# Reordering the schedule of the first four tiles and the batch-1 projections and scores across the tensor, scalar, vector and GpSimd queues

A Trainium2 kernel in raw Bass, reviewed for correctness before it was run.

## The reference

~~~python
import numpy as np
import jax
import jax.numpy as jnp
def _softmax(x, axis=-1):
    return jax.nn.softmax(x, axis=axis)
def _gelu(x):
    return jax.nn.gelu(x, approximate=True)
def _silu(x):
    return jax.nn.silu(x)
def _sigmoid(x):
    return jax.nn.sigmoid(x)
def _layernorm(x, axis=-1, eps=1e-05):
    m = jnp.mean(x, axis=axis, keepdims=True)
    v = jnp.var(x, axis=axis, keepdims=True)
    return (x - m) / jnp.sqrt(v + eps)
def _scatter_add(tgt, idx, src, axis=0):
    return tgt.at[idx].add(src)
def _segment_sum(src, seg, n):
    return jax.ops.segment_sum(src, seg, n)
kernel_name = 'mk_flamingo_gated_d1_seqx_r4_60addc'
def setup_inputs(seed: int=0):
    np.random.seed(seed)
    _w = jnp.asarray
    def _rec_inputs():
        import jax
        import jax.numpy as jnp
        _rk = jax.random.key(seed)
        x = 0.5 + 0.2887 * jax.random.normal(jax.random.fold_in(_rk, 1), (4, 512, 512), jnp.float32)
        _lenS = 512 - jax.random.randint(jax.random.fold_in(_rk, 7), (4,), 0, max(1, 512 // 4) + 1, jnp.int32)
        _lenS2 = 512 - jax.random.randint(jax.random.fold_in(_rk, 8), (4,), 0, max(1, 512 // 4) + 1, jnp.int32)
        _ctx_512P = jax.random.normal(jax.random.fold_in(_rk, 11), (4, 16, 128), jnp.float32)
        _ctx_512c = jax.random.dirichlet(jax.random.fold_in(_rk, 511), 0.3 * jnp.ones((16,), jnp.float32), (4, 512))
        _ctx_512t = jnp.einsum('bsk,bkd->bsd', _ctx_512c, _ctx_512P)
        _ctx_512t = _ctx_512t * jax.lax.rsqrt(jnp.mean(jnp.square(_ctx_512t)) + 1e-12) * 0.953939
        ctx_512 = 7.22013e-05 + 1.00017 * (_ctx_512t + 0.3 * jax.random.normal(jax.random.fold_in(_rk, 611), (4, 512, 128), jnp.float32))
        _validS = jnp.arange(512)[None, :] < _lenS[:, None]
        _validS2 = jnp.arange(512)[None, :] < _lenS2[:, None]
        _causal = jnp.tril(jnp.ones((512, 512), dtype=bool))
        mask_SxS2_bk1 = jnp.broadcast_to(_validS2[0:1, :], (512, 512))
        mask_BxS2_bf0 = jnp.logical_not(jnp.ones((4, 512), dtype=bool))
        _g = jax.random.normal(jax.random.fold_in(_rk, 9001), (2, 1), jnp.float32)
        _g = jnp.sign(_g) * jnp.maximum(jnp.abs(_g), 1.0) + (_g == 0) * 1.0
        g_xattn = _g[0]
        g_ffn = _g[1]
        return (x, ctx_512, mask_SxS2_bk1, mask_BxS2_bf0, g_xattn, g_ffn)
    x, ctx_512, mask_SxS2_bk1, mask_BxS2_bf0, g_xattn, g_ffn = _rec_inputs()
    def _L0_xattn_setup():
        import jax, jax.numpy as jnp
        import numpy as np
        B, S, H = (8, 512, 128)
        key = jax.random.key(seed)
        kq, kk, kqc, kwq, kwk = jax.random.split(key, 5)
        q = jax.random.normal(kq, (B, S, H), dtype=jnp.float32)
        k = jax.random.normal(kk, (B, S, H), dtype=jnp.float32)
        qc_score = jax.random.uniform(kqc, (B, S, S), dtype=jnp.float32)
        attn_mask = jnp.triu(jnp.ones((S, S), dtype=bool), k=1)
        key_padding_mask = jnp.zeros((B, S), dtype=bool)
        scale = 1.0 / np.sqrt(H)
        Wq = jax.random.normal(kwq, (H, H), dtype=jnp.float32) * scale
        Wk = jax.random.normal(kwk, (H, H), dtype=jnp.float32) * scale
        bq = jnp.zeros((H,), dtype=jnp.float32)
        bk = jnp.zeros((H,), dtype=jnp.float32)
        return {'q': q, 'k': k, 'attn_mask': attn_mask, 'key_padding_mask': key_padding_mask, 'qc_score': qc_score, 'Wq': Wq, 'bq': bq, 'Wk': Wk, 'bk': bk}
    _L0_xattn_all = _L0_xattn_setup()
    _L0_xattn_in = {k: v for k, v in _L0_xattn_all.items() if k in ('Wq', 'bq', 'Wk', 'bk')}
    del _L0_xattn_all
    def _L0_ffn_setup():
        import jax, jax.numpy as jnp
        import numpy as np
        EPS = 1e-05
        def _quant_weight(w):
            scale = jnp.mean(jnp.abs(w)) + EPS
            wq = jnp.clip(jnp.round(w / scale), -1.0, 1.0)
            return (wq, scale)
        def _quant_act(x):
            s = jnp.max(jnp.abs(x), axis=-1, keepdims=True) / 127.0 + EPS
            xq = jnp.clip(jnp.round(x / s), -128.0, 127.0)
            return (xq, s)
        def _qlinear(x, w):
            wq, ws = _quant_weight(w)
            xq, xs = _quant_act(x)
            y = jnp.einsum('bsi,oi->bso', xq, wq)
            return y * xs * ws
        key = jax.random.key(seed)
        k1, k2, k3, k4 = jax.random.split(key, 4)
        H, I = (512, 2048)
        x = jax.random.normal(k1, (4, 1024, H), dtype=jnp.float32)
        w_gate = jax.random.normal(k2, (I, H), dtype=jnp.float32) * (1.0 / np.sqrt(H))
        w_up = jax.random.normal(k3, (I, H), dtype=jnp.float32) * (1.0 / np.sqrt(H))
        w_down = jax.random.normal(k4, (H, I), dtype=jnp.float32) * (1.0 / np.sqrt(I))
        return {'x': x, 'w_gate': w_gate, 'w_up': w_up, 'w_down': w_down}
    _L0_ffn_all = _L0_ffn_setup()
    _L0_ffn_in = {k: v for k, v in _L0_ffn_all.items() if k in ('w_gate', 'w_up', 'w_down')}
    del _L0_ffn_all
    return {'x': x, 'ctx_512': ctx_512, 'mask_SxS2_bk1': mask_SxS2_bk1, 'mask_BxS2_bf0': mask_BxS2_bf0, 'g_xattn': g_xattn, 'g_ffn': g_ffn, 'L0_xattn_Wq': _L0_xattn_in['Wq'], 'L0_xattn_bq': _L0_xattn_in['bq'], 'L0_xattn_Wk': _L0_xattn_in['Wk'], 'L0_xattn_bk': _L0_xattn_in['bk'], 'L0_ffn_w_gate': _L0_ffn_in['w_gate'], 'L0_ffn_w_up': _L0_ffn_in['w_up'], 'L0_ffn_w_down': _L0_ffn_in['w_down']}
def reference(x, ctx_512, mask_SxS2_bk1, mask_BxS2_bf0, g_xattn, g_ffn, L0_xattn_Wq, L0_xattn_bq, L0_xattn_Wk, L0_xattn_bk, L0_ffn_w_gate, L0_ffn_w_up, L0_ffn_w_down):
    import jax
    import jax.numpy as jnp
    def _L0_xattn_ref(q, k, attn_mask, key_padding_mask, qc_score, Wq, bq, Wk, bk):
        import jax, jax.numpy as jnp
        import numpy as np
        B, S, H = (8, 512, 128)
        qp = jnp.einsum('bsh,oh->bso', q, Wq) + bq
        kp = jnp.einsum('bth,oh->bto', k, Wk) + bk
        scaling = jnp.asarray(float(H) ** (-0.5), dtype=qp.dtype)
        scores = jnp.einsum('bsh,bth->bst', qp, kp) * scaling
        scores = scores * qc_score
        mask = attn_mask[None, :, :] | key_padding_mask[:, None, :]
        scores = jnp.where(mask, -jnp.inf, scores)
        return jax.nn.softmax(scores, axis=-1)
    def _L0_ffn_ref(x, w_gate, w_up, w_down):
        import jax, jax.numpy as jnp
        import numpy as np
        EPS = 1e-05
        def _quant_weight(w):
            scale = jnp.mean(jnp.abs(w)) + EPS
            wq = jnp.clip(jnp.round(w / scale), -1.0, 1.0)
            return (wq, scale)
        def _quant_act(x):
            s = jnp.max(jnp.abs(x), axis=-1, keepdims=True) / 127.0 + EPS
            xq = jnp.clip(jnp.round(x / s), -128.0, 127.0)
            return (xq, s)
        def _qlinear(x, w):
            wq, ws = _quant_weight(w)
            xq, xs = _quant_act(x)
            y = jnp.einsum('bsi,oi->bso', xq, wq)
            return y * xs * ws
        gate = jax.nn.silu(_qlinear(x, w_gate))
        up = _qlinear(x, w_up)
        return _qlinear(gate * up, w_down)
    x = x + jnp.tanh(g_xattn[0]) * _L0_xattn_ref(ctx_512, ctx_512, mask_SxS2_bk1, mask_BxS2_bf0, _layernorm(x, axis=-1), L0_xattn_Wq, L0_xattn_bq, L0_xattn_Wk, L0_xattn_bk)
    x = x + jnp.tanh(g_ffn[0]) * _L0_ffn_ref(_layernorm(x, axis=-1), L0_ffn_w_gate, L0_ffn_w_up, L0_ffn_w_down)
    return x
_drawn_inputs = setup_inputs
def setup_inputs(seed=0):
    import zlib
    import numpy as np
    out = dict(_drawn_inputs(seed))
    spreads = {'L0_xattn_bq': (0.0, 0.793), 'L0_xattn_bk': (0.0, 2.0)}
    factors = {}
    for name, (base, spread) in spreads.items():
        noise = np.random.default_rng([zlib.crc32(name.encode()), seed]).standard_normal(out[name].shape)
        drawn = base * np.exp(spread * noise) if base else spread * noise
        out[name] = jnp.asarray(drawn.astype(out[name].dtype))
    for name, factor in factors.items():
        out[name] = (out[name] * factor).astype(out[name].dtype)
    return out
~~~

## The kernel before

This version passed the check below.

Parts that the change does not touch are left out, as marked.

~~~python
from contextlib import ExitStack
import numpy as np
import concourse.bass as bass
from concourse import mybir
F32 = mybir.dt.float32
F16 = mybir.dt.float16
BF16 = mybir.dt.bfloat16
U8 = mybir.dt.uint8
ALU = mybir.AluOpType
ACT = mybir.ActivationFunctionType
AX = mybir.AxisListType
P = 128
B, S, D = 4, 512, 512
H = 128
I = 2048
TILES = S // P
T = B * TILES
KD = D // P
KI = I // P
NC = I // 512
CH = KD * 512
NH = 4
WARM = 8
EPS_LN = 1e-5
EPS_Q = 1e-5
QMAX = 127.0
LOW = 1536.0
ROUND = 1.5 * 2.0 ** 23
MAGIC = ROUND + float(0x6600)
MASKED = -1.5e35
NEG = -3.4028234663852886e38
SCALING = float(H) ** -0.5
GROUPS = [(0, 2), (2, 4), (4, 8), (8, 12), (12, 16)]
# ... lines 34 to 37 left out
def flamingo_block(nc, x, ctxT, attn_mask, pad_mask, gains, wqT, wkT, biases, w_gate, w_up, w_down, out):
    stack = ExitStack()
    with stack:
        def sb(name, shape, dt=F32):
            return stack.enter_context(nc.sbuf_tensor(name, shape, dt))
        def pb(name, shape, dt=F32):
            return stack.enter_context(nc.psum_tensor(name, shape, dt))
        def sem(name):
            return stack.enter_context(nc.semaphore(name))
        stage_a = sb("stage_a", [P, NC, CH])
        stage_b = sb("stage_b", [P, NC, CH])
        gate_w = sb("gate_w", [P, NC, KD, 512], BF16)
        up_w = sb("up_w", [P, NC, KD, 512], BF16)
        down_w = sb("down_w", [P, NC, KD, 512], BF16)
        abs_part = sb("abs_part", [P, 3, NC])
        wscale = sb("wscale", [P, 3])
        winv = sb("winv", [P, 3])
# ... lines 55 to 115 left out
        pD = pb("pD", [P, 512])
        pA = pb("pA", [P, 512])
        pT16 = [p[:, :].bitcast(F16).rearrange("p (k t) -> p k t", t=P) for p in pT]
        pA16 = pA[:, :].bitcast(F16).rearrange("p (k t) -> p k t", t=P)
        first_banks = [pA, pT[0], pT[1], pU[0]]
        x23 = stage_b[:, 0:2, :].rearrange("p n (j d) -> p (n j) d", d=D)
        def xt(t):
# ... lines 123 to 129 left out
        x_loaded = [sem(f"x_loaded{g}") for g in range(len(GROUPS))]
        w_loaded = [sem(f"w_loaded{n}") for n in range(3 * NC)]
        stored = sem("stored")
        consts = sem("consts")
# ... lines 134 to 139 left out
        wsum_done = sem("wsum_done")
        wsum_read = sem("wsum_read")
        wscale_done = sem("wscale_done")
        winv_done = sem("winv_done")
# ... lines 144 to 152 left out
        q_ready = sem("q_ready")
        k_ready = sem("k_ready")
        stats1_part = sem("stats1_part")
        stats1_done = sem("stats1_done")
# ... lines 157 to 159 left out
        score_done = sem("score_done")
        scored = sem("scored")
        masked = sem("masked")
        negb_ready = sem("negb_ready")
# ... lines 164 to 187 left out
        xT_done = sem("xT_done")
        xqT_ready = sem("xqT_ready")
        gate_done = sem("gate_done")
        up_done = sem("up_done")
# ... lines 192 to 205 left out
        HQ_BY = ["AP" if t < TILES else "VA" if t % TILES == 1 or t == T - 1 else "AA" for t in range(T)]
# ... lines 207 to 211 left out
        ABS_BY = ["AAAA", "AVAA", "AAAA"]
        ROUND_BY = ["PPPV", "PVPP", "PPPP"]
        SIGN_BY = ["VAVA", "VVAA", "AAAA"]
# ... lines 215 to 219 left out
        def count(table, who, m, n):
            return "".join(table)[:NC * m + n + 1].count(who)
        block = stack.enter_context(nc.Block())
        @block.sync
        def _(sp):
# ... lines 225 to 236 left out
            def load_w(m, n):
                if m == 2:
                    wait_ternary(sp, 0, n)
                sp.dma_start(stages[m][:, n, :], w_dram[m][n]).then_inc(w_loaded[NC * m + n], 16)
            def store(t):
                sp.wait_ge(final_ready, t + 1)
# ... lines 243 to 252 left out
            load_w(0, 3)
            for n in range(NC):
                load_w(1, n)
            load_ctx(1)
            load_x(2)
            for n in range(NC):
                load_w(2, n)
            load_ctx(2)
# ... lines 261 to 267 left out
        def _(pool):
# ... lines 269 to 271 left out
            def attn_mask_bias(j0, j1):
                pool.tensor_scalar(attn_bias[:, j0:j1, :], attn_u8[:, j0 * S:j1 * S].rearrange("p (j t) -> p j t", t=S),
                                   MASKED, 1.0, ALU.mult, ALU.mult).then_inc(bias_made, 1)
            def mask(t):
                b, j = divmod(t, TILES)
                if t >= 2:
# ... lines 278 to 344 left out
                part = hid[:, t % NH, h * 1024:(h + 1) * 1024]
                pool.tensor_scalar(part, part, inv2[:, t:t + 1], MAGIC, ALU.mult, ALU.add).then_inc(hq_pool, 1)
            pool.memset(ones[:, :], 1.0).then_inc(consts, 1)
            pool.memset(round_c[:, :], ROUND).then_inc(consts, 1)
            pool.memset(nround_c[:, :], -ROUND).then_inc(consts, 1)
            pool.memset(magic_c[:, :], MAGIC).then_inc(consts, 1)
            pool.memset(halves[:, 0:1], 0.5).then_inc(consts, 1)
            pool.memset(halves[:, 1:2], -0.5).then_inc(consts, 1)
            pool.memset(ident32[:, :], 0.0).then_inc(ident_made, 1)
            pool.wait_ge(ident_made, 1)
            pool.affine_select(out=ident32[:, :], in_=ident32[:, :], compare_op=ALU.not_equal, fill=1.0,
                               base=0, pattern=[[-1, P]], channel_multiplier=1).then_inc(ident_made, 1)
            pool.wait_ge(ident_made, 2)
            pool.tensor_copy(ident[:, :], ident32[:, :]).then_inc(ident_made, 1)
            pool.wait_ge(consts, 6)
            pool.wait_ge(mask_loaded, 32)
            pad_mask_bias(0, 1)
            attn_mask_bias(0, 2)
            rstd(0)
            pool.wait_ge(bias_made, 2)
            mask(0)
            mask(1)
            attn_mask_bias(2, 4)
            pad_mask_bias(1, 4)
            pool.wait_ge(bias_made, 4)
            mask(2)
            mask(3)
            rstd(1)
            std2(0)
            weight_round(0, 0)
            weight_round(0, 1)
            gate_scales(0)
            weight_round(0, 2)
            mask(4)
            mask(5)
            std2(1)
            weight_round(1, 0)
            weight_round(1, 2)
            weight_round(1, 3)
            gate_scales(1)
            up_scales(0)
            up_scales(1)
            rstd(2)
            mask(6)
            for n in range(NC):
                weight_round(2, n)
            mask(7)
            scale_out(0)
            quantise_hidden(0, 1)
            scale_out(1)
            quantise_hidden(1, 1)
            residual1(4)
            residual1(5)
            scale_out(2)
            quantise_hidden(2, 1)
            centre(4)
            centre(5)
            std2(2)
            residual1(6)
            residual1(7)
            quantise_x(4)
            quantise_x(5)
            gate_scales(2)
            up_scales(2)
            centre(6)
            centre(7)
            std2(3)
            scale_out(3)
            quantise_hidden(3, 1)
            quantise_x(6)
            quantise_x(7)
            gate_scales(3)
            up_scales(3)
            rstd(3)
            mask(8)
            mask(9)
            for t in range(TILES, T):
                s, b = t % TILES, t // TILES
                a = TILES * (b + 1)
                p = a // 2
                more = b + 1 < B
                if s == 0 and b >= 2:
                    quantise_x(t + 2)
                    quantise_x(t + 3)
                    gate_scales(t // 2 + 1)
                    up_scales(t // 2 + 1)
                if more:
                    if s == 0:
                        mask(a + 2)
                    if s == 1:
                        mask(a + 3)
                    if s == 2:
                        residual1(a)
# ... lines 438 to 443 left out
                    if s == 3:
# ... lines 445 to 451 left out
                        if b + 2 < B:
                            rstd(b + 3)
                            mask(a + 4)
                            mask(a + 5)
                scale_out(t)
        @block.scalar
        def _(act):
            def weight_abs(m, n):
                act.wait_ge(w_loaded[NC * m + n], 16)
                act.activation(ternary[m][:, n, :, :].rearrange("p k n -> p (k n)"), stages[m][:, n, :], ACT.Abs,
                               accum_out=abs_part[:, m, n:n + 1]).then_inc(abs_act, 1)
            def weight_sign(m, n):
                if ROUND_BY[m][n] == "P":
                    act.wait_ge(w_round_pool, count(ROUND_BY, "P", m, n))
                else:
                    act.wait_ge(w_round_dve, count(ROUND_BY, "V", m, n))
                act.activation(ternary[m][:, n, :, :].rearrange("p k n -> p (k n)"), stages[m][:, n, :], ACT.Sign,
                               bias=nround_c[:, :]).then_inc(w_ready_act, 1)
            def q_copy(b):
                act.wait_ge(q_done, b + 1)
                if b >= 2:
                    act.wait_ge(score_done, TILES * (b - 1))
                act.activation(qT[:, b % 2, :], pA[:, :], ACT.Identity, scale=SCALING, bias=bqs[:, :])\
                    .then_inc(q_ready, 1)
            def k_copy(b):
                act.wait_ge(k_done, b + 1)
                act.activation(kT[:, b % 2, :], pA[:, :], ACT.Identity, bias=bias_s[:, 1:2]).then_inc(k_ready, 1)
            def exp(t):
                act.wait_ge(negb_ready, group_of(t) + 1)
# ... lines 481 to 486 left out
            def quantise_x(t):
                act.wait_ge(ninv1_ready, t // 2 + 1)
                act.activation(probs[:, t % TILES, :], probs[:, t % TILES, :], ACT.Identity,
                               scale=ninv1[:, t:t + 1], bias=magic_c[:, :]).then_inc(xq_act, 1)
            def silu(t, n):
                c = NC * t + n
                if n == 0:
                    if t % 2 == 0:
                        act.wait_ge(act_g_ready, t // 2 + 1)
                    if t >= NH:
                        act.wait_ge(hidT_done, 2 * (t - NH) + 2)
                    if t == NH - 1:
                        act.wait_ge(bias_made, 4)
                act.wait_ge(gate_done, c + 1)
                act.activation(hid[:, t % NH, n * 512:(n + 1) * 512], pG[n % 2][:, :], ACT.Silu,
                               scale=act_g[:, t:t + 1]).then_inc(silu_done, 1)
            def quantise_hidden(t, h):
                act.wait_ge(inv2_ready, t + 1)
                part = hid[:, t % NH, h * 1024:(h + 1) * 1024]
                act.activation(part, part, ACT.Identity, scale=inv2[:, t:t + 1], bias=magic_c[:, :])\
                    .then_inc(hq_act, 1)
            def copy_hiddenT(t, h):
                act.wait_ge(hidT_done, 2 * t + h + 1)
                if t:
                    act.wait_ge(down_half, 2 * (t - 1) + h + 1)
                act.activation(hidT[:, 8 * h:8 * h + 8, :], pT16[h], ACT.Copy, bias=-LOW).then_inc(hidT_ready, 1)
            act.dma_start(wq_s[:, :], wqT).then_inc(wq_loaded, 16)
            act.dma_start(bias_s[:, :], biases).then_inc(bias_loaded, 16)
            act.dma_start(wk_s[:, :], wkT).then_inc(wk_loaded, 16)
            act.dma_start(tanh_raw[:, :], gains.broadcast_to([P, 2])).then_inc(gains_loaded, 16)
            act.wait_ge(gains_loaded, 16)
            act.activation(tanh_g[:, :], tanh_raw[:, :], ACT.Tanh).then_inc(tanh_done, 1)
            act.wait_ge(bqs_done, 1)
            q_copy(0)
            k_copy(0)
            weight_abs(0, 0)
            weight_abs(0, 1)
            exp(0)
            exp(1)
            weight_abs(0, 2)
            weight_abs(0, 3)
            centre(0)
            centre(1)
            exp(2)
            exp(3)
            act.wait_ge(consts, 6)
            weight_abs(1, 0)
            quantise_x(0)
            quantise_x(1)
            weight_sign(0, 1)
            weight_abs(1, 2)
            weight_abs(1, 3)
            silu(0, 0)
            silu(0, 1)
            weight_sign(0, 3)
            centre(2)
            centre(3)
            silu(0, 2)
            silu(0, 3)
            quantise_x(2)
            quantise_x(3)
            weight_sign(1, 2)
            silu(1, 0)
            silu(1, 1)
            weight_abs(2, 0)
            silu(1, 2)
            silu(1, 3)
            weight_abs(2, 1)
            weight_sign(1, 3)
            q_copy(1)
            weight_abs(2, 2)
            k_copy(1)
            weight_abs(2, 3)
            for n in range(NC):
                silu(2, n)
            quantise_hidden(0, 0)
            for n in range(NC):
                silu(3, n)
                weight_sign(2, n)
            copy_hiddenT(0, 0)
            copy_hiddenT(0, 1)
            quantise_hidden(1, 0)
            copy_hiddenT(1, 0)
            copy_hiddenT(1, 1)
            for t in range(TILES, 2 * TILES):
                exp(t)
            quantise_hidden(2, 0)
            q_copy(2)
            copy_hiddenT(2, 0)
            k_copy(2)
            quantise_hidden(3, 0)
            for t in range(TILES, T):
                s, b = t % TILES, t // TILES
                a = TILES * (b + 1)
                more = b + 1 < B
                silu(t, 0)
                copy_hiddenT(t - 2, 1)
                if s == 3 and b + 2 < B:
                    q_copy(b + 2)
                silu(t, 1)
                if t > TILES and HQ_BY[t - 1][0] == "A":
                    quantise_hidden(t - 1, 0)
                if s == 3 and b + 2 < B:
                    k_copy(b + 2)
                silu(t, 2)
                if t > TILES:
                    quantise_hidden(t - 1, 1)
                silu(t, 3)
                copy_hiddenT(t - 1, 0)
                if s == 1 and more:
                    for j in range(TILES):
                        exp(a + j)
            copy_hiddenT(T - 2, 1)
            quantise_hidden(T - 1, 1)
            for h in range(2):
                copy_hiddenT(T - 1, h)
        @block.tensor
        def _(pe):
            def weight_sum(m):
                pe.wait_ge(abs_act, count(ABS_BY, "A", m, NC - 1))
                if "V" in ABS_BY[m]:
                    pe.wait_ge(abs_dve, count(ABS_BY, "V", m, NC - 1))
                if m:
                    pe.wait_ge(wsum_read, m)
                pe.matmul(pD[:, 0:NC], ones[:, :], abs_part[:, m, :], start=True, stop=True)\
                  .then_inc(wsum_done, 1)
            def project_q(b):
                pe.wait_ge(ctx_loaded[b], 16)
                pe.matmul(pA[:, :], wq_s[:, :], ctx_s[:, b % 2, :], start=True, stop=True).then_inc(q_done, 1)
            def project_k(b):
                pe.wait_ge(q_ready, b + 1)
                pe.matmul(pA[:, :], wk_s[:, :], ctx_s[:, b % 2, :], start=True, stop=True).then_inc(k_done, 1)
            def score(t, bank):
                b, j = divmod(t, TILES)
                pe.matmul(bank[:, :], qT[:, b % 2, j * P:(j + 1) * P], kT[:, b % 2, :], start=True, stop=True)\
                  .then_inc(score_done, 1)
            def transpose_x(p):
# ... lines 624 to 632 left out
                ins.then_inc(xT_done, 1)
            def gate(t, n):
                c = NC * t + n
                if n == 0 and t % 2 == 0:
                    pe.wait_ge(xqT_ready, t // 2 + 1)
                if t == 0:
                    wait_ternary(pe, 0, n)
# ... lines 640 to 644 left out
                ins.then_inc(gate_done, 1)
            def up(t, n):
                c = NC * t + n
                if t == 0:
                    wait_ternary(pe, 1, n)
# ... lines 650 to 655 left out
            def transpose_hidden(t, h):
                halves16 = hid[:, t % NH, :].bitcast(F16).rearrange("p (c two) -> p c two", two=2)
                if HQ_BY[t][h] == "A":
                    pe.wait_ge(hq_act, hq_count("A", t, h))
                elif HQ_BY[t][h] == "V":
                    pe.wait_ge(hq_dve, hq_count("V", t, h))
                else:
                    pe.wait_ge(hq_pool, hq_count("P", t, h))
                if t:
                    pe.wait_ge(hidT_ready, 2 * t + h - 1)
                for k in range(8):
                    c0 = (8 * h + k) * P
                    ins = pe.transpose(pT16[h][:, k, :], halves16[:, c0:c0 + P, 0], ident[:, :])
                ins.then_inc(hidT_done, 1)
            def down(t, quarter):
                if t == 0:
                    wait_ternary(pe, 2, quarter)
                elif quarter == 0:
                    pe.wait_ge(final_ready, t)
                if quarter % 2 == 0:
                    pe.wait_ge(hidT_ready, 2 * t + quarter // 2 + 1)
                for k in range(4 * quarter, 4 * quarter + 4):
                    ins = pe.matmul(pD[:, :], hidT[:, k, :], down_w[:, k // KD, k % KD, :],
                                    start=k == 0, stop=k == KI - 1)
                if quarter % 2 == 1:
                    ins.then_inc(down_half, 1)
            pe.wait_ge(consts, 1)
            for _ in range(WARM):
                pe.matmul(pU[1][:, 0:P], ones[:, :], ones[:, :], start=True, stop=True)
            pe.wait_ge(wq_loaded, 16)
            project_q(0)
            pe.wait_ge(wk_loaded, 16)
            project_k(0)
            pe.wait_ge(k_ready, 1)
            for t in range(TILES):
                score(t, first_banks[t])
            pe.wait_ge(consts, 6)
            pe.wait_ge(ident_made, 3)
            pe.wait_ge(scored, 1)
            weight_sum(0)
            transpose_x(0)
            gate(0, 0)
            gate(0, 1)
            weight_sum(1)
            gate(0, 2)
            gate(0, 3)
            pe.wait_ge(xqT_ready, 1)
            transpose_x(1)
            for n in range(NC):
                gate(1, n)
                up(0, n)
            pe.wait_ge(xqT_ready, 2)
            project_q(1)
            gate(2, 0)
            up(1, 0)
            project_k(1)
            gate(2, 1)
            up(1, 1)
            weight_sum(2)
            pe.wait_ge(k_ready, 2)
            score(4, pA)
            gate(2, 2)
            up(1, 2)
            gate(2, 3)
            up(1, 3)
            pe.wait_ge(scored, 5)
            score(5, pA)
            gate(3, 0)
            up(2, 0)
            transpose_hidden(0, 0)
            gate(3, 1)
            up(2, 1)
            pe.wait_ge(scored, 6)
            score(6, pA)
            transpose_hidden(0, 1)
            gate(3, 2)
            up(2, 2)
            gate(3, 3)
            up(2, 3)
            pe.wait_ge(scored, 7)
            score(7, pA)
            up(3, 0)
            up(3, 1)
            transpose_hidden(1, 0)
            pe.wait_ge(wsum_read, 3)
            down(0, 0)
            down(0, 1)
            up(3, 2)
            down(0, 2)
            transpose_hidden(1, 1)
            down(0, 3)
            up(3, 3)
            pe.wait_ge(scored, 2 * TILES)
            project_q(2)
            down(1, 0)
            down(1, 1)
            project_k(2)
            transpose_hidden(2, 0)
            down(1, 2)
            down(1, 3)
            pe.wait_ge(k_ready, 3)
            transpose_x(2)
            transpose_hidden(2, 1)
            pe.wait_ge(xqT_ready, 3)
            transpose_x(3)
            for t in range(TILES, T):
                s, b = t % TILES, t // TILES
                a = TILES * (b + 1)
                p = a // 2
                more = b + 1 < B
                if s == 2 and more:
                    gate(t, 0)
                    up(t, 0)
                    down(t - 2, 0)
                    down(t - 2, 1)
                    gate(t, 1)
                    up(t, 1)
                    down(t - 2, 2)
                    down(t - 2, 3)
                    gate(t, 2)
                    up(t, 2)
                    transpose_hidden(t - 1, 0)
                    gate(t, 3)
                    up(t, 3)
                    transpose_hidden(t - 1, 1)
                    continue
                gate(t, 0)
                up(t, 0)
                if s == 0 and more:
                    pe.wait_ge(k_ready, b + 2)
                    pe.wait_ge(xqT_ready, 2 * b + (1 if b >= 2 else 2))
                    score(a, pA)
                if s == 1 and more:
                    pe.wait_ge(scored, a + 2)
                    score(a + 2, pA)
                if s == 3 and b + 2 < B:
                    pe.wait_ge(scored, a + TILES)
                    project_q(b + 2)
                down(t - 2, 0)
                gate(t, 1)
                up(t, 1)
                if s == 0 and b >= 2:
                    if more:
                        pe.wait_ge(scored, a + 1)
                    transpose_x(t // 2 + 1)
                if s == 3 and b + 2 < B:
                    project_k(b + 2)
                down(t - 2, 1)
                gate(t, 2)
                up(t, 2)
                if s == 0 and more:
                    pe.wait_ge(scored, a + 1)
                    pe.wait_ge(xqT_ready, 2 * b + 2)
                    score(a + 1, pA)
                if s == 1 and more:
                    pe.wait_ge(scored, a + 3)
                    score(a + 3, pA)
                transpose_hidden(t - 1, 0)
                down(t - 2, 2)
                gate(t, 3)
                up(t, 3)
                transpose_hidden(t - 1, 1)
                if s == 3 and more:
                    if b + 2 < B:
                        pe.wait_ge(k_ready, b + 3)
                    else:
                        pe.wait_ge(scored, a + TILES)
                    transpose_x(p)
                down(t - 2, 3)
            for q in range(4):
                down(T - 2, q)
            for h in range(2):
                transpose_hidden(T - 1, h)
            for q in range(4):
                down(T - 1, q)
        @block.vector
        def _(dve):
            def stats1(t0, t1):
# ... lines 834 to 836 left out
                for t in range(t0, t1):
                    dve.wait_ge(stats1_part, t + 1)
                    dve.bn_aggr(mv1[:, t, :], st1[:, t, :]).then_inc(stats1_done, 1)
            def score(t, bank):
                dve.wait_ge(score_done, t + 1)
                dve.wait_ge(stats1_done, t + 1)
                if t >= TILES:
                    dve.wait_ge(xT_done, (t - TILES) // 2 + 1)
                dve.scalar_tensor_tensor(probs[:, t % TILES, :], xt(t), mv1[:, t, 0:1], bank[:, :],
                                         ALU.subtract, ALU.mult).then_inc(scored, 1)
                dve.wait_ge(scored, t + 1)
                dve.wait_ge(mask_ready, t + 1)
                dve.tensor_tensor_reduce(probs[:, t % TILES, :], probs[:, t % TILES, :], mask_bias[:, t % 2, :],
                                         1.0, NEG, ALU.add, ALU.max, mx[:, t:t + 1]).then_inc(masked, 1)
            def exp_bias(g):
                t0, t1 = GROUPS[g]
                dve.wait_ge(masked, t1)
                dve.wait_ge(rstd1_ready, g + 1)
                dve.scalar_tensor_tensor(negb[:, t0:t1], mx[:, t0:t1], -1.0, rstd1[:, t0:t1], ALU.mult, ALU.mult)\
                   .then_inc(negb_ready, 1)
            def gate_sums(g):
                t0, t1 = GROUPS[g]
                dve.wait_ge(exp_done, t1)
# ... lines 860 to 866 left out
            def residual1(t):
                dve.wait_ge(rgate_ready, group_of(t) + 1)
                dve.scalar_tensor_tensor(xt(t), probs[:, t % TILES, :], rgate[:, t:t + 1], xt(t),
                                         ALU.mult, ALU.add).then_inc(x2_dve, 1)
            def stats2(t):
                if t < TILES:
                    dve.wait_ge(x2_dve, t + 1)
# ... lines 874 to 885 left out
            def inverse_x(p):
# ... lines 887 to 894 left out
                dve.tensor_scalar(ninv1[:, t0:t1], rec1[:, t0:t1], -QMAX, None, ALU.mult).then_inc(ninv1_ready, 1)
            def reciprocal_scale(p):
                t0, t1 = pair(p)
                dve.wait_ge(act_e_ready, p + 1)
                dve.reciprocal(rec_e[:, t0:t1], act_e[:, t0:t1]).then_inc(rec_e_done, 1)
            def copy_xT(p):
                b = p // 2
                dve.wait_ge(xT_done, p + 1)
                if b >= 2:
                    dve.wait_ge(up_done, NC * (TILES * (b - 2) + 2 * (p % 2) + 2))
                dve.tensor_scalar(xqT[:, b % 2, 2 * (p % 2):2 * (p % 2) + 2, :, :].rearrange("p j k t -> p (j k) t"),
                                  pA16, -LOW, None, ALU.add).then_inc(xqT_ready, 1)
            def product(t, n):
                c = NC * t + n
                dve.wait_ge(up_done, c + 1)
                dve.wait_ge(silu_done, c + 1)
                part = hid[:, t % NH, n * 512:(n + 1) * 512]
                dve.tensor_tensor(part, pU[n % 2][:, :], part, ALU.mult).then_inc(prod_done, 1)
            def absmax_hidden(t, h):
                dve.wait_ge(prod_done, NC * t + 2 * h + 2)
                dve.tensor_reduce(am2[:, t, h:h + 1], hid[:, t % NH, h * 1024:(h + 1) * 1024], AX.X, ALU.max,
                                  apply_absolute_value=True).then_inc(am2_part, 1)
# ... lines 917 to 925 left out
            def quantise_hidden(t, h):
                dve.wait_ge(inv2_ready, t + 1)
                part = hid[:, t % NH, h * 1024:(h + 1) * 1024]
                dve.tensor_scalar(part, part, inv2[:, t:t + 1], MAGIC, ALU.mult, ALU.add).then_inc(hq_dve, 1)
            def residual2(t):
                dve.wait_ge(down_half, 2 * t + 2)
                dve.wait_ge(oscale_ready, t + 1)
                dve.scalar_tensor_tensor(xt(t), pD[:, :], out_scale[:, t:t + 1], xt(t), ALU.mult, ALU.add)\
                   .then_inc(final_ready, 1)
            def weight_abs(m, n):
                dve.wait_ge(w_loaded[NC * m + n], 16)
                dve.tensor_reduce(abs_part[:, m, n:n + 1], stages[m][:, n, :], AX.X, ALU.add,
                                  apply_absolute_value=True).then_inc(abs_dve, 1)
            def weight_scale(m):
                dve.wait_ge(wsum_done, m + 1)
                dve.tensor_reduce(wsum[:, m:m + 1], pD[:, 0:NC], AX.X, ALU.add).then_inc(wsum_read, 1)
                dve.wait_ge(wsum_read, m + 1)
                dve.tensor_scalar(wscale[:, m:m + 1], wsum[:, m:m + 1], 1.0 / (D * I), EPS_Q, ALU.mult, ALU.add)\
                   .then_inc(wscale_done, 1)
# ... lines 945 to 961 left out
                    dve.wait_ge(w_round_dve, count(ROUND_BY, "V", m, n))
                dve.tensor_scalar(chunk, stages[m][:, n, :], ROUND, 1.0, ALU.subtract, ALU.min).then_inc(w_upper, 1)
                dve.wait_ge(w_upper, count(SIGN_BY, "V", m, n))
                dve.tensor_scalar(chunk, chunk, -1.0, None, ALU.max).then_inc(w_ready_dve, 1)
            dve.wait_ge(bias_loaded, 16)
            dve.tensor_scalar(bqs[:, :], bias_s[:, 0:1], SCALING, None, ALU.mult).then_inc(bqs_done, 1)
            stats1(0, 2)
            score(0, first_banks[0])
            score(1, first_banks[1])
            exp_bias(0)
            stats1(2, 4)
            score(2, first_banks[2])
            dve.wait_ge(tanh_done, 1)
            gate_sums(0)
            residual1(0)
            residual1(1)
            stats2(0)
            stats2(1)
            score(3, first_banks[3])
            exp_bias(1)
            absmax_x(0)
            absmax_x(1)
            inverse_x(0)
            weight_scale(0)
            weight_round(0, 3)
            weight_ternary(0, 0)
            gate_sums(1)
            copy_xT(0)
            residual1(2)
            residual1(3)
            stats2(2)
            stats2(3)
            weight_abs(1, 1)
            weight_ternary(0, 2)
            weight_scale(1)
            absmax_x(2)
            absmax_x(3)
            inverse_x(1)
            weight_round(1, 1)
            weight_ternary(1, 0)
            weight_ternary(1, 1)
            copy_xT(1)
            stats1(4, 8)
            reciprocal_scale(0)
            reciprocal_scale(1)
            product(0, 0)
            product(0, 1)
            absmax_hidden(0, 0)
            product(0, 2)
            product(0, 3)
            absmax_hidden(0, 1)
            inverse_hidden(0)
            product(1, 0)
            product(1, 1)
            weight_scale(2)
            absmax_hidden(1, 0)
            score(4, pA)
            product(1, 2)
            product(1, 3)
            absmax_hidden(1, 1)
            inverse_hidden(1)
            score(5, pA)
            product(2, 0)
            product(2, 1)
            absmax_hidden(2, 0)
            score(6, pA)
            product(2, 2)
            product(2, 3)
            absmax_hidden(2, 1)
            inverse_hidden(2)
            score(7, pA)
            exp_bias(2)
            product(3, 0)
            product(3, 1)
            absmax_hidden(3, 0)
            product(3, 2)
            gate_sums(2)
            residual2(0)
            product(3, 3)
            absmax_hidden(3, 1)
            inverse_hidden(3)
            stats2(4)
            stats2(5)
            residual2(1)
            absmax_x(4)
            absmax_x(5)
            inverse_x(2)
            stats2(6)
            stats2(7)
            copy_xT(2)
            reciprocal_scale(2)
            absmax_x(6)
            absmax_x(7)
            inverse_x(3)
            copy_xT(3)
            reciprocal_scale(3)
            stats1(8, 12)
            for t in range(TILES, T):
                s, b = t % TILES, t // TILES
                a = TILES * (b + 1)
                p = a // 2
                g = b + 2
                more = b + 1 < B
                if t > TILES:
                    residual2(t - 3)
                product(t, 0)
                if t > TILES and HQ_BY[t - 1][0] == "V":
                    quantise_hidden(t - 1, 0)
                if more:
                    if s == 0:
                        score(a, pA)
                    if s == 1:
                        score(a + 2, pA)
                    if s == 3:
                        absmax_x(a)
                        absmax_x(a + 1)
                        inverse_x(p)
                if s == 2 and more:
                    gate_sums(g)
                product(t, 1)
                absmax_hidden(t, 0)
                if s == 0 and b >= 2:
                    copy_xT(t // 2 + 1)
                    reciprocal_scale(t // 2 + 1)
                product(t, 2)
                if more:
                    if s == 0:
                        score(a + 1, pA)
                    if s == 1:
                        score(a + 3, pA)
                        exp_bias(g)
                    if s == 2:
                        stats2(a)
                        stats2(a + 1)
                    if s == 3:
                        stats2(a + 2)
                        stats2(a + 3)
                product(t, 3)
                absmax_hidden(t, 1)
                inverse_hidden(t)
                if s == 3 and more:
                    copy_xT(p)
                    reciprocal_scale(p)
                    absmax_x(a + 2)
                    absmax_x(a + 3)
# ... lines 1107 to 1110 left out
            for t in range(T - 3, T):
                residual2(t)
_TRANSPOSED = ("ctx_512", "L0_xattn_Wq", "L0_xattn_Wk", "L0_ffn_w_gate", "L0_ffn_w_up", "L0_ffn_w_down")
def _laid_out(inputs):
# ... lines 1115 to 1117 left out
    for name in ("L0_ffn_w_gate", "L0_ffn_w_up"):
        a[name] = a[name].reshape(KD, P, NC, 512).transpose(2, 1, 0, 3).reshape(NC, P, CH)
    a["L0_ffn_w_down"] = a["L0_ffn_w_down"].reshape(NC, KD, P, 512).transpose(0, 2, 1, 3).reshape(NC, P, CH)
    a["mask_SxS2_bk1"] = a["mask_SxS2_bk1"].reshape(TILES, P, S).transpose(1, 0, 2).reshape(P, TILES * S)
    a["mask_BxS2_bf0"] = a["mask_BxS2_bf0"].reshape(1, B * S)
# ... lines 1123 to 1125 left out
_INS = ["x", "ctx_512", "mask_SxS2_bk1", "mask_BxS2_bf0", "gains", "L0_xattn_Wq", "L0_xattn_Wk", "biases",
        "L0_ffn_w_gate", "L0_ffn_w_up", "L0_ffn_w_down"]
def kernel(**inputs):
# ... lines 1129 to 1133 left out
    for name in _INS:
        a = np.ascontiguousarray(laid[name])
        arrays[f"in_{name}"] = a
        args.append(nc.dram_tensor(f"in_{name}", a.shape, mybir.dt.from_np(a.dtype), kind="ExternalInput").ap())
    out = nc.dram_tensor("out", (B, S, D), F32, kind="ExternalOutput").ap()
# ... lines 1139 to 1142 left out
~~~

## The change

The change pulls the batch-1 query and key projections and score tiles 4 to 7 forward among the gate and up matmuls of tiles 0 to 2. Hidden-state transposes and the first down projections are spread between the remaining gate and up matmuls to keep the tensor engine dense. The ACT, DVE and Pool queues are rearranged to match: copies, sign passes, masks, softmax work and residuals move to where their inputs should be ready. The arithmetic is unchanged; only the order within each engine's queue differs.

~~~diff
--- before.py
+++ after.py
@@ -385,11 +385,11 @@
             up_scales(0)
             up_scales(1)
             rstd(2)
             mask(6)
+            mask(7)
             for n in range(NC):
                 weight_round(2, n)
-            mask(7)
             scale_out(0)
             quantise_hidden(0, 1)
             scale_out(1)
             quantise_hidden(1, 1)
@@ -537,41 +537,46 @@
             weight_abs(1, 2)
             weight_abs(1, 3)
             silu(0, 0)
             silu(0, 1)
+            q_copy(1)
             weight_sign(0, 3)
             centre(2)
             centre(3)
             silu(0, 2)
             silu(0, 3)
+            k_copy(1)
             quantise_x(2)
             quantise_x(3)
             weight_sign(1, 2)
             silu(1, 0)
             silu(1, 1)
             weight_abs(2, 0)
             silu(1, 2)
             silu(1, 3)
+            weight_sign(1, 3)
             weight_abs(2, 1)
-            weight_sign(1, 3)
-            q_copy(1)
             weight_abs(2, 2)
-            k_copy(1)
             weight_abs(2, 3)
             for n in range(NC):
                 silu(2, n)
             quantise_hidden(0, 0)
-            for n in range(NC):
-                silu(3, n)
-                weight_sign(2, n)
+            silu(3, 0)
             copy_hiddenT(0, 0)
+            weight_sign(2, 0)
+            silu(3, 1)
+            weight_sign(2, 1)
+            silu(3, 2)
             copy_hiddenT(0, 1)
+            weight_sign(2, 2)
+            silu(3, 3)
             quantise_hidden(1, 0)
-            copy_hiddenT(1, 0)
-            copy_hiddenT(1, 1)
+            weight_sign(2, 3)
             for t in range(TILES, 2 * TILES):
                 exp(t)
+            copy_hiddenT(1, 0)
             quantise_hidden(2, 0)
+            copy_hiddenT(1, 1)
             q_copy(2)
             copy_hiddenT(2, 0)
             k_copy(2)
             quantise_hidden(3, 0)
@@ -696,67 +701,72 @@
             transpose_x(0)
             gate(0, 0)
             gate(0, 1)
             weight_sum(1)
+            pe.wait_ge(xqT_ready, 1)
+            project_q(1)
             gate(0, 2)
             gate(0, 3)
-            pe.wait_ge(xqT_ready, 1)
+            project_k(1)
+            gate(1, 0)
+            up(0, 0)
+            gate(1, 1)
+            up(0, 1)
+            pe.wait_ge(k_ready, 2)
             transpose_x(1)
-            for n in range(NC):
-                gate(1, n)
-                up(0, n)
+            gate(1, 2)
+            up(0, 2)
             pe.wait_ge(xqT_ready, 2)
-            project_q(1)
+            score(4, pA)
+            gate(1, 3)
+            up(0, 3)
+            pe.wait_ge(scored, 5)
+            score(5, pA)
             gate(2, 0)
             up(1, 0)
-            project_k(1)
+            weight_sum(2)
             gate(2, 1)
             up(1, 1)
-            weight_sum(2)
-            pe.wait_ge(k_ready, 2)
-            score(4, pA)
+            pe.wait_ge(scored, 6)
+            score(6, pA)
             gate(2, 2)
             up(1, 2)
+            transpose_hidden(0, 0)
             gate(2, 3)
             up(1, 3)
-            pe.wait_ge(scored, 5)
-            score(5, pA)
+            pe.wait_ge(scored, 7)
+            score(7, pA)
             gate(3, 0)
             up(2, 0)
-            transpose_hidden(0, 0)
+            transpose_hidden(0, 1)
             gate(3, 1)
             up(2, 1)
-            pe.wait_ge(scored, 6)
-            score(6, pA)
-            transpose_hidden(0, 1)
             gate(3, 2)
             up(2, 2)
+            transpose_hidden(1, 0)
             gate(3, 3)
             up(2, 3)
-            pe.wait_ge(scored, 7)
-            score(7, pA)
+            pe.wait_ge(wsum_read, 3)
             up(3, 0)
+            down(0, 0)
             up(3, 1)
-            transpose_hidden(1, 0)
-            pe.wait_ge(wsum_read, 3)
-            down(0, 0)
             down(0, 1)
+            transpose_hidden(1, 1)
             up(3, 2)
             down(0, 2)
-            transpose_hidden(1, 1)
+            up(3, 3)
             down(0, 3)
-            up(3, 3)
             pe.wait_ge(scored, 2 * TILES)
             project_q(2)
+            transpose_hidden(2, 0)
             down(1, 0)
             down(1, 1)
             project_k(2)
-            transpose_hidden(2, 0)
             down(1, 2)
+            transpose_hidden(2, 1)
             down(1, 3)
             pe.wait_ge(k_ready, 3)
             transpose_x(2)
-            transpose_hidden(2, 1)
             pe.wait_ge(xqT_ready, 3)
             transpose_x(3)
             for t in range(TILES, T):
                 s, b = t % TILES, t // TILES
@@ -1002,53 +1012,53 @@
             weight_ternary(1, 1)
             copy_xT(1)
             stats1(4, 8)
             reciprocal_scale(0)
-            reciprocal_scale(1)
             product(0, 0)
             product(0, 1)
             absmax_hidden(0, 0)
             product(0, 2)
+            score(4, pA)
             product(0, 3)
             absmax_hidden(0, 1)
             inverse_hidden(0)
+            score(5, pA)
             product(1, 0)
+            weight_scale(2)
+            reciprocal_scale(1)
             product(1, 1)
-            weight_scale(2)
+            score(6, pA)
             absmax_hidden(1, 0)
-            score(4, pA)
             product(1, 2)
             product(1, 3)
             absmax_hidden(1, 1)
             inverse_hidden(1)
-            score(5, pA)
+            score(7, pA)
+            exp_bias(2)
             product(2, 0)
             product(2, 1)
             absmax_hidden(2, 0)
-            score(6, pA)
             product(2, 2)
             product(2, 3)
             absmax_hidden(2, 1)
             inverse_hidden(2)
-            score(7, pA)
-            exp_bias(2)
+            gate_sums(2)
             product(3, 0)
             product(3, 1)
             absmax_hidden(3, 0)
             product(3, 2)
-            gate_sums(2)
-            residual2(0)
+            stats2(4)
             product(3, 3)
             absmax_hidden(3, 1)
             inverse_hidden(3)
-            stats2(4)
+            residual2(0)
             stats2(5)
-            residual2(1)
             absmax_x(4)
             absmax_x(5)
             inverse_x(2)
             stats2(6)
             stats2(7)
+            residual2(1)
             copy_xT(2)
             reciprocal_scale(2)
             absmax_x(6)
             absmax_x(7)
~~~

## The check

The check is the build for the chip, then a run in the instruction-level simulator with its race detector on. The run must end, and the outputs must be finite and agree with the reference within bounds. The ways it can end:

A. it passes
B. a data race: two accesses to the same memory (SBUF, PSUM or DRAM) that nothing orders, a PSUM bank conflict among them
C. a semaphore race: a wait that different increments can meet, or an increment or clear that is not ordered with a wait and can change what the wait sees
D. deadlock or hang: instructions wait on each other for ever, whether the build finds the cycle, the simulator stops, or the run times out
E. NaN or inf turns up in an output or on the way
F. wrong values: finite, but they differ from the reference by more than the check allows
G. a read of memory that was never written or still holds another tile's data, or an access out of bounds
H. the build refuses the kernel: no space, an operand or instruction that the hardware rules do not allow, or a check of the builder such as low-precision accumulation
I. the chip stops the program with an error

## The review, before the run

Every queue runs in order and all synchronisation is by hand. A pure reordering therefore risks at least two things: a wait placed ahead of the work that satisfies it, and reuse of a bank or buffer whose guard was an ordering that has now gone.

**Bank pA.** The new PE chain is `transpose_x(0)`, `project_q(1)`, `project_k(1)`, `transpose_x(1)`, `score(4..7)`.
- `pe.wait_ge(xqT_ready, 1)` protects the read by `copy_xT(0)`.
- `project_k` waits for `q_ready` 2, and `transpose_x(1)` sits behind `k_ready` 2.
- `score(4)` sits behind `xqT_ready` 2, and later scores behind `scored` 5, 6 and 7.

This chain is safe.

**Bank pU[0].** `up(0, 0)` now precedes `transpose_x(1)`. DVE read `score(3)` from this bank before `copy_xT(0)`, so `xqT_ready` 1 covers it.

**probs.** Score tiles 4 and 5 need `xT_done` 1; tiles 6 and 7 need 2. The DVE wait is unchanged. Safe.

**ACT `q_copy(1)` and `k_copy(1)`.** `q_copy(1)` follows `silu(0, 1)`, and PE issues `project_q(1)` after `gate(0, 1)`. `k_copy(1)` follows `silu(0, 3)`, and `project_k(1)` follows `gate(0, 3)`. No cycle.

**`weight_sign(1, 3)`.** It needs `silu(1, 3)`, hence `gate(1, 3)`, which precedes `up(0, 3)`. The order of `w_ready_act` increments is kept.

**`mask(7)` before `weight_round(2, n)`.** The mask slot is released by tile 5's `masked`, and DVE's `score(5)` precedes `weight_scale(2)`. Safe.

**`reciprocal_scale(1)`.** It still precedes `inverse_hidden(2)`, the first inverse of its pair. Safe.

**Hidden transposes against the gates.** This place deserves the least trust. PE now reads:

`gate(2, 2)`, `up(1, 2)`, `transpose_hidden(0, 0)`, `gate(2, 3)`

`HQ_BY[0]` is `"AP"`, so `transpose_hidden(0, 0)` executes `pe.wait_ge(hq_act, hq_count("A", t, h))`, which asks for the first ACT quantisation. On ACT that increment comes from `quantise_hidden(0, 0)`. It still stands after `for n in range(NC): silu(2, n)`.

The last of those, `silu(2, 3)`, has c = 4·2 + 3 = 11 and executes `act.wait_ge(gate_done, c + 1)`, that is 12. When PE reaches the transpose it has issued 4 gates for tile 0, 4 for tile 1 and 3 for tile 2. So `gate_done` can reach only 11.

The twelfth increment belongs to `gate(2, 3)`, queued behind the blocked transpose. PE waits on ACT for `hq_act`, and ACT waits on PE for `gate_done`. No other engine increments either semaphore, so timing cannot break the cycle.

In the earlier version this transpose came after `gate(3, 0)`, by which time `gate_done` was 13. The ACT queue was not changed to match.

The other engines follow. DVE stops at `product(1, 3)`, because `up(1, 3)` is also behind the transpose.

The same shape occurs again later. `transpose_hidden(1, 0)` stands before `gate(3, 3)`, while ACT's `quantise_hidden(1, 0)` stands after `silu(3, 3)`, which needs `gate_done` 16. Repairing the first cycle alone would expose the second. Either the transposes must follow the fourth gate of those tiles, or the ACT quantisations must move ahead of `silu(2, 3)` and `silu(3, 3)`.

**What could fail sooner.** Up to the stall, every reused bank and buffer examined has a wait in front of it. Shapes, dtypes and instructions are untouched, so the build rules and numerics have no new exposure. Some helper bodies are left out, but `gate`'s `ins.then_inc(gate_done, 1)` and both blocking waits are visible.

Chances: A 2%, B 1%, C 1%, D 94%, E 0.5%, F 0.5%, G 0.5%, H 0.3%, I 0.2%.

Forecast: D

## The result

The version deadlocked.

~~~text
DeadlockException: Deadlock detected!
simulate(): machine quiescent with 54 timeline(s) still parked — deadlock:
  core 0 I-1030: parked on DeviceAcquire { device: Engine { engine: PE, component: WAIT_STAGE }, role: OTHER, parts: DeviceParts { mask: 65535, mode: 0 } }
  core 0 I-1030: parked on SemWait { wait: SyncWait { sync_type: semaphore, id: 193, ant_name: Some("hq_act"), wait_mode: sem_ge_imm, wait_value: Some(1), wait_reg: None }, receive_overhead_ns: 29 }
  core 0 I-1031: parked on DeviceAcquire { device: Engine { engine: PE, component: WAIT_STAGE }, role: OTHER, parts: DeviceParts { mask: 65535, mode: 0 } }
  core 0 I-1032: parked on DeviceAcquire { device: Engine { engine: PE, component: WAIT_STAGE }, role: OTHER, parts: DeviceParts { mask: 65535, mode: 0 } }
  core 0 I-1033: parked on DeviceAcquire { device: Engine { engine: PE, component: WAIT_STAGE }, role: OTHER, parts: DeviceParts { mask: 65535, mode: 0 } }
  core 0 I-1034: parked on DeviceAcquire { device: Engine { engine: PE, component: WAIT_STAGE }, role: OTHER, parts: DeviceParts { mask: 65535, mode: 0 } }
  core 0 I-1035: parked on DeviceAcquire { device: Engine { engine: PE, component: WAIT_STAGE }, role: OTHER, parts: DeviceParts { mask: 65535, mode: 0 } }
  core 0 I-1036: parked on DeviceAcquire { device: Engine { engine: PE, component: WAIT_STAGE }, role: OTHER, parts: DeviceParts { mask: 65535, mode: 0 } }
  core 0 I-1037: parked on DeviceAcquire { device: Engine { engine: PE, component: WAIT_STAGE }, role: OTHER, parts: DeviceParts { mask: 65535, mode: 0 } }
  core 0 I-1049: parked on DeviceAcquire { device: Engine { engine: PE, component: ISSUE_QUEUE }, role: OTHER, parts: DeviceParts { mask: 65535, mode: 0 } }
  core 0 I-1049: parked on DeviceAc
~~~

## The repair

A later version passed the same check. Against the failing version:

~~~diff
--- before.py
+++ after.py
@@ -551,31 +551,33 @@
             silu(1, 0)
             silu(1, 1)
             weight_abs(2, 0)
             silu(1, 2)
             silu(1, 3)
             weight_sign(1, 3)
             weight_abs(2, 1)
             weight_abs(2, 2)
             weight_abs(2, 3)
-            for n in range(NC):
-                silu(2, n)
+            silu(2, 0)
+            silu(2, 1)
             quantise_hidden(0, 0)
+            silu(2, 2)
+            silu(2, 3)
             silu(3, 0)
             copy_hiddenT(0, 0)
             weight_sign(2, 0)
             silu(3, 1)
             weight_sign(2, 1)
             silu(3, 2)
             copy_hiddenT(0, 1)
             weight_sign(2, 2)
+            quantise_hidden(1, 0)
             silu(3, 3)
-            quantise_hidden(1, 0)
             weight_sign(2, 3)
             for t in range(TILES, 2 * TILES):
                 exp(t)
             copy_hiddenT(1, 0)
             quantise_hidden(2, 0)
             copy_hiddenT(1, 1)
             q_copy(2)
             copy_hiddenT(2, 0)
             k_copy(2)
~~~

## Which parts matter

Each of these was run through the same check:

- only the part of the repair at lines 560 to 563 (from `for n in range(NC):`) of the failing version: deadlocked, as before
- only the part of the repair at lines 571 to 572 (from `silu(3, 3)`) of the failing version: deadlocked, as before

## Why

**The fault.** Two semaphores run in opposite directions between the tensor and scalar queues, and the new order makes each wait depend on the other. The waiter and the holder, in code order:

- Tensor queue: `gate(2, 2)`, `up(1, 2)`, `transpose_hidden(0, 0)`, `gate(2, 3)`, `up(1, 3)`.
- Scalar queue: `for n in range(NC): silu(2, n)`, then `quantise_hidden(0, 0)`.

`HQ_BY[0]` is `"AP"`, so the transpose of half 0 executes `pe.wait_ge(hq_act, hq_count("A", t, h))`. The tool prints this wait: PE instruction I-1030 is parked on `hq_act`, `sem_ge_imm`, `wait_value: Some(1)`. A value of 1 asks for the first scalar-engine quantisation, which is `quantise_hidden(0, 0)`.

That quantisation stands behind the last trip of the silu loop, n = 3. There c = 4·2 + 3 = 11, and `act.wait_ge(gate_done, c + 1)` asks for 12. Before the transpose the tensor queue holds four gates of tile 0, four of tile 1 and three of tile 2, which makes 11. The twelfth is `gate(2, 3)`, behind the parked transpose. Neither queue can move, whatever the timing.

In the earlier version `transpose_hidden(0, 0)` came after `gate(3, 0)`, when 13 gates had been issued.

**The second cycle.** The same shape stands further on. The tensor queue has `gate(3, 2)`, `up(2, 2)`, `transpose_hidden(1, 0)`, `gate(3, 3)`. The scalar queue has `silu(3, 3)`, then `quantise_hidden(1, 0)`. `silu(3, 3)` asks `gate_done` for 16, and only 15 gates precede the transpose. The transpose in turn waits for the scalar quantisation of tile 1, half 0. The failing run never reached this place. In the earlier version the transpose followed `gate(3, 3)`.

**The repair.** It changes only the scalar queue.

- At lines 560 to 563, `quantise_hidden(0, 0)` moves to stand after `silu(2, 1)`, before `silu(2, 2)` and `silu(2, 3)`. The silus still ahead of it need at most 10 gates, and 11 are issued. Its own wait on `inv2_ready` is fed by `inverse_hidden(0)`, which depends on tile 0's products, and the gates and ups for those precede the transpose.
- At lines 571 to 572, `quantise_hidden(1, 0)` moves ahead of `silu(3, 3)`. The silus still ahead of it need at most 15 gates, and 15 are issued.

Each part run alone still deadlocked, so both are needed. With only lines 571 to 572 repaired, the first cycle is untouched. With only lines 560 to 563 repaired, the second remains. Together they pass. This is a cure: the circular order itself is gone, and no wait was removed or weakened.

The other edits of the change are not the fault as they stand. They include the early `q_copy(1)` and `k_copy(1)`, the earlier scores, `mask(7)`, and the moved residuals and statistics. All of them remain in the version that passed.

**Not settled.** The messages of the two partial runs are not printed, so the second cycle rests on the code and on the fact that the first part alone still deadlocked. Moving `quantise_hidden(0, 0)` only ahead of `silu(2, 3)` should also break the first cycle, with the second still to be repaired; moving the two transposes behind the fourth gate should break both (neither was run).

## On a chip

The chip would hang too: each engine's wait can be met only by an instruction queued behind the other engine's wait, and the Trainium skill's "Debugging Trainium Hangs" lists an unsatisfiable set of semaphore waits among the causes of a kernel hang. The Trainium skill's "TensorE: Matmul & The Clock Gate" says that only weight loads are pulled ahead while matmuls keep program order, and that the scalar queue is strict FIFO, so neither engine could slip past the stall. No chip run is shown.

## The review in hindsight

The review named the fault and chose the right letter. The deciding step was to count `gate_done` at the transpose: "When PE reaches the transpose it has issued 4 gates for tile 0, 4 for tile 1 and 3 for tile 2. So `gate_done` can reach only 11." It set that against the 12 that `silu(2, 3)` demands ahead of `quantise_hidden(0, 0)`. The tool's parked wait on `hq_act` for 1 agrees.

It did not stop at the first cycle. "Repairing the first cycle alone would expose the second" fits the partial run in which only lines 560 to 563 were repaired and the kernel still deadlocked. The repair took the second of the two remedies it offered.

One real looseness: it says of `weight_sign(1, 3)` that "It needs `silu(1, 3)`". The printed body of `weight_sign` waits only on the rounding semaphores; it merely stands behind that silu in the queue. The conclusion there was unaffected.

## What to carry to other kernels

When work moves earlier in one engine's queue, find the increment that each moved wait needs, then list everything ahead of that increment in the other engine's queue. Any wait there that points back must be met by instructions standing before the moved wait, so count the increments on both sides. After finding one such cycle, look for the same pattern at the next tile: here two cycles lay one behind the other, and repairing either alone still deadlocked.
